# A change to a kernel

A Trainium2 kernel in raw Bass for eight cores. Each change is traced through the code before it is run; then its result is given, and at the end why.

## The inputs

From the reference program:

~~~python
kernel_name = 'mk_adaln_attn_ffn_d1_seqx_r4_9bdb05'
~~~

The reference program's inputs, by name, type and shape, before any split over the cores:

~~~text
x: float32 [4, 512, 512]
cond_2048: float32 [4, 512]
L0_cond_W_ih: float32 [512, 1536]
L0_cond_W_hh: float32 [512, 1536]
L0_cond_b_ih: float32 [1536]
L0_cond_b_hh: float32 [1536]
L0_attn_w_q_a: float32 [512, 384]
L0_attn_q_a_ln: float32 [384]
L0_attn_w_q_b: float32 [384, 3072]
L0_attn_w_kv_a: float32 [512, 192]
L0_attn_kv_a_ln: float32 [128]
L0_attn_w_kv_b: float32 [128, 4096]
L0_attn_w_out: float32 [2048, 512]
L0_cond2_rms_weight: float32 [512]
L0_cond2_Wk: float32 [512, 512]
L0_cond2_Wo: float32 [512, 512]
L0_cond2_ln_gamma: float32 [512]
L0_cond2_ln_beta: float32 [512]
L0_ffn_W_up: float32 [2048, 512]
L0_ffn_W_gate: float32 [2048, 512]
L0_ffn_W_down: float32 [512, 2048]
~~~

## The kernel

This version passes the check below. Parts that the changes do not touch are left out, as marked.

~~~python
from contextlib import ExitStack
import concourse.bass as bass
import numpy as np
from concourse import mybir
F32 = mybir.dt.float32
F16 = mybir.dt.float16
BF16 = mybir.dt.bfloat16
ACT = mybir.ActivationFunctionType
ALU = mybir.AluOpType
AX_X = mybir.AxisListType.X
NCORES = 8
P = 128
B, T, D = 4, 512, 512
HALVES = NCORES // B
C = D // P
NT = T // P
NH = 16
QL, KL = 384, 128
DN, DR, DV = 128, 64, 128
# ... lines 20 to 22 left out
TO = T // HALVES
NO = TO // P
NBLK, BLK = 8, T // 8
QSCALE = float(1.0 / np.sqrt(DN + DR))
RMS_EPS = 1e-6
TERN_EPS = 1e-8
UP = 64.0
# ... lines 30 to 36 left out
HALF_P = P // 2
WIDTHS = (P, HALF_P)
TILES = [(0, P)] + [(start, HALF_P) for start in range(P, T, HALF_P)]
UNITS = [(q, tuple(range(h, h + P // width))) for q, (_, width) in enumerate(TILES) for h in range(0, NH, P // width)]
NU = len(UNITS)
FIRST = [next(g for g, unit in enumerate(UNITS) if unit[0] == q) for q in range(len(TILES))]
FIRST_UNIT = {P: 13, HALF_P: 12}
LATENT = {P: dict(q=(1, 2, 3), kv=(4, 5), keep_q=3, keep_kv=5, squares=(4, 6), keys=7, sums=(7, 8), mean=8, diagonal=9,
                  spread=11, scale=11, parts=12, rows=13),
          HALF_P: dict(q=(1, 1, 2), kv=(2, 3), keep_q=2, keep_kv=3, squares=(3, 4), keys=5, sums=(7, 7), mean=7,
                       diagonal=8, spread=10, scale=10, parts=11, rows=12)}
PACE = {P: 3, HALF_P: 6}
PHASES = {P: dict(project_rope=1, project=1, copy_q=1, rotate=2, scores_latent=6, scores_rope=6, row_max=6, exponent=7,
                  normalise=7, turn_probs=9, copy_probs=9, values=11, copy_o=11, output=14),
          HALF_P: dict(project_rope=1, project=1, copy_q=1, rotate=1, scores_latent=4, scores_rope=5, row_max=5,
                       exponent=6, normalise=6, turn_probs=8, copy_probs=8, values=12, copy_o=12, output=15)}
SPLIT_PHASES = dict(low_q=2, low_probs=9)
SPLIT = len(TILES) - 2
# ... lines 55 to 63 stand in the diff
def flat(x):
    return x.rearrange("p a b -> p (a b)")
def rope_leads(g):
    return len(UNITS[g][1]) > 1 or UNITS[g][1][0] % 2 == 0
def ropes_until(g):
    return sum(rope_leads(i) for i in range(g + 1))
def background():
    parts = {}
    at = 0
    for g, (q, _) in enumerate(UNITS[:FIRST[-1]]):
        pace = TILES[q][1]
        if g == FIRST[q]:
            at = max(at, sum(TILES[q]) + FIRST_UNIT[pace])
        before_last = q == len(TILES) - 2
        phases = {**PHASES[pace], **(SPLIT_PHASES if before_last else AT_END[pace].get(FIRST[q + 1] - g, {}))}
        for name, phase in phases.items():
            parts.setdefault(at + phase, []).append((name, g))
        if g + 1 in FIRST:
            parts.setdefault(at + phases["output"], []).append(("add_attention", g))
            parts.setdefault(at + phases["output"] + 1, []).append(("sum_blocks", g))
        at += PACE[pace]
    late = {part for step, names in parts.items() if step >= T for part in names}
    assert late == {(name, FIRST[-1] - 1) for name in ("values", "copy_o", "output", "add_attention", "sum_blocks")}
    return {step: names for step, names in parts.items() if step < T}
def key_chunks(q):
    end = sum(TILES[q])
    return [(k, min(P, end - k * P)) for k in range((end + P - 1) // P)]
def build(nc, a):
    tern_scratch = nc.dram_tensor("tern_scratch", [3, P, C * F], F16, kind="Internal").ap()
    with ExitStack() as ctx:
        def sem(name):
            return ctx.enter_context(nc.semaphore(name))
        def sb(stack, name, shape, dt=F32):
            return stack.enter_context(nc.sbuf_tensor(name, shape, dt))
        bank = [ctx.enter_context(nc.psum_tensor(f"bank{i}", [P, 512], F32)) for i in range(8)]
        ident = sb(ctx, "ident", [P, P])
# ... lines 100 to 111 left out
        with ExitStack() as st:
            recurrence_and_attention(nc, a, tern_scratch, sem, lambda *r: sb(st, *r), bank, ident, ones, minus_half,
                                     x1_t, block_parts, w_scale, late, tern, ld_tern, mix_w, small, ld_small)
        with ExitStack() as st:
            mixing_and_expert(nc, a, sem, lambda *r: sb(st, *r), bank, ident, ones, minus_half, x1_t, block_parts, w_scale,
                              tern, ld_tern, mix_w, small, ld_small)
def recurrence_and_attention(nc, a, tern_scratch, sem, sb, bank, ident, ones, minus_half, x1_t, block_parts, w_scale, late,
# ... lines 119 to 128 left out
    wqk = wqk_mem[:].bitcast(F16).rearrange("p (h s n) -> p h s n", h=NH, s=2)
# ... lines 130 to 144 left out
    prob, prob_t = (fold_flat[:, i * 2 * T:(i + 1) * 2 * T].rearrange("p (s n) -> p s n", s=2) for i in range(2))
# ... lines 146 to 157 left out
    kv_rows = x_t[:, 2].rearrange("p (k n) -> p k n", k=NT)
# ... lines 159 to 163 left out
    rope = sb("rope", [P, T])
    rope_q = sb("rope_q", [P, 2, T])
# ... lines 166 to 177 left out
    q_t = sb("q_t", [P, 2, P])
    q_rot = sb("q_rot", [P, 2, P])
    split_q = flat(q_t[:]).bitcast(F16).rearrange("p (i s n) -> p i s n", i=2, s=2)
    split_prob = flat(prob_t).bitcast(F16).rearrange("p (i s n) -> p i s n", i=2, s=2)
    split_kv = raw[:, 0].bitcast(F16).rearrange("p (s n) -> p s n", s=2)
    split_rows = raw[:, 1].bitcast(F16).rearrange("p (s k n) -> p s k n", s=2, k=NT)
    negmax = sb("negmax", [P, 2])
# ... lines 185 to 190 stand in the diff
        return n_bank if g > FIRST[-1] and (g - FIRST[-1]) % 2 else s_bank
    ld_whh = [sem(f"ld_whh{c}") for c in range(C)]
    ld_wih = [sem(f"ld_wih{c}") for c in range(C)]
    ld_x = [sem("ld_x_first"), sem("ld_x_rest")]
    ld_const = sem("ld_const")
    ld_att = sem("ld_att")
# ... lines 197 to 214 left out
    keys_high, keys_low, q_low, probs_low = sem("keys_high"), sem("keys_low"), sem("q_low"), sem("probs_low")
# ... lines 216 to 225 left out
    rope_mm, rot_done, proj_mm, q_copied = sem("rope_mm"), sem("rot_done"), sem("proj_mm"), sem("q_copied")
    s_mm, max_done, exp_done, inv_done, norm_done = (sem("s_mm"), sem("max_done"), sem("exp_done"), sem("inv_done"),
                                                     sem("norm_done"))
    tr_mm, pt_done, pv_mm, o_done, y_mm, x1_done = (sem("tr_mm"), sem("pt_done"), sem("pv_mm"), sem("o_done"),
                                                    sem("y_mm"), sem("x1_done"))
    GI_STEP = 2
    N_GI = 2 * GC * (NT - 1)
# ... lines 233 to 239 left out
    START = {start + width: q for q, (start, width) in enumerate(TILES[:-1])}
    def latent_at(t):
        for end, q in START.items():
            phases = LATENT[TILES[q][1]]
# ... lines 244 to 247 left out
    def vector_has_work(t):
# ... lines 249 to 251 left out
        head, k = divmod(t - FOLD_STEP, FOLD_PACE)
        if 0 <= head < NH and (k != 1 or head % 2 == 0):
            return True
        _, r, phases = latent_at(t)
        return r is not None and r in [phases[name] for name in ("keep_q", "keep_kv", "mean", "diagonal", "scale", "parts")]
# ... lines 257 to 268 left out
    with nc.Block() as block:
        @block.sync
        def _(sp):
# ... lines 272 to 312 left out
            sp.wait_ge(r_and_s, 2 * T)
            sp.wait_ge(n_put, T)
            sp.wait_ge(rz_put, T)
# ... lines 316 to 318 left out
        def _(pe):
# ... lines 320 to 338 left out
            def fold_vo(head, half):
                if half == 0 and head == 0:
                    pe.wait_ge(gi_kept, GC * (NT - 1))
                elif half == 0:
                    pe.wait_ge(vo_out, head)
                cols = slice(half * D // 2, half * D // 2 + D // 2)
# ... lines 345 to 373 left out
            def latent_q(q, m):
                start, width = TILES[q]
                if m == 0:
# ... lines 377 to 382 left out
                    elif q > SPLIT:
                        pe.wait_ge(q_low, FIRST[q] - SPLIT_UNIT)
                    else:
                        pe.wait_ge(q_copied, FIRST[q])
# ... lines 387 to 393 left out
            def latent_kv(q, i):
                start, width = TILES[q]
                if i == 0 and q > 0:
                    pe.wait_ge(rot_done, FIRST[q])
# ... lines 398 to 404 left out
            def square_sums(q, half):
                width = TILES[q][1]
                pe.wait_ge(sq_done, 2 * q + 1 + half)
                if half == 0:
                    if q > 0:
                        pe.wait_ge(o_done, FIRST[q])
                    else:
                        pe.wait_ge(limit_step, 1)
                for m in ((0, 1), (2,))[half]:
                    pe.matmul(o_bank[0:width, 0:1], lat_sq[:, m, 0:width], ones[:, 0:1], start=(m == 0),
                              stop=(m == QC - 1))
                if half == 1:
# ... lines 417 to 425 left out
            def spread_keys(q):
                width = TILES[q][1]
                pe.wait_ge(raw_done, 3 * q + 3)
                pe.matmul(rope_bank[:, 2 * P:2 * P + width], dup[:], k_turned[:, 0:width], start=True, stop=True
                          ).then_inc(dup_mm, 1)
            def value_rows(q):
                start, width = TILES[q]
                pe.wait_ge(lat_done, 4 * q + 1)
                if q > SPLIT:
                    pe.wait_ge(probs_low, FIRST[q] - SPLIT_UNIT)
                elif q > 0:
                    pe.wait_ge(pt_done, FIRST[q])
                first, end = start // P * P, start + width
                pe.transpose(turn_bank[0:end - first, 0:P], kv_t[:, first:end], ident[:]).then_inc(kvr_mm, 1)
            def project_rope(g):
                q, heads = UNITS[g]
                width = TILES[q][1]
                if g == FIRST[q]:
                    pe.wait_ge(krot_done, q + 1)
# ... lines 445 to 470 stand in the diff
            def scores_latent(g):
                q, _ = UNITS[g]
                start, width = TILES[q]
                end = start + width
                if q >= SPLIT:
                    pe.wait_ge(q_low, g - SPLIT_UNIT + 1)
                    if g == FIRST[q]:
                        pe.wait_ge(keys_low, 2 * (q - SPLIT) + 3)
                else:
                    pe.wait_ge(q_copied, g + 1)
                if g > FIRST[-1]:
                    pe.wait_ge(exp_done, g - 1)
                elif g > 0:
                    pe.wait_ge(exp_done, g)
                if q >= SPLIT:
                    for n, (w, part) in enumerate(PRODUCTS):
                        pe.matmul(score_bank(g)[:, 0:end], split_q[:, g % 2, w], split_kv[:, part, 0:end],
                                  start=(n == 0), stop=False, skip_group_check=True)
                    return
                pe.matmul(score_bank(g)[:, 0:end], q_t[:, g % 2], kv_t[:, 0:end], start=True, stop=False,
                          skip_group_check=True)
            def scores_rope(g):
                q, _ = UNITS[g]
                start, width = TILES[q]
                end, mask = start + width, sum(w for w in WIDTHS if w > width)
                pe.wait_ge(rot_done, g + 1)
                pe.matmul(score_bank(g)[:, start:end], ident_bf[:], causal[:, mask:mask + width], start=False, stop=False,
                          skip_group_check=True)
                pe.matmul(score_bank(g)[:, 0:end], q_rot[:, g % 2], k_rot[:, 0:end], start=False, stop=True,
                          skip_group_check=True).then_inc(s_mm, 1)
            def turn_probs(g):
                q, _ = UNITS[g]
                pe.wait_ge(norm_done, g + 1)
                if g == FIRST[q]:
                    if q >= SPLIT:
                        pe.wait_ge(keys_low, 2 * (q - SPLIT) + 4)
                    else:
                        pe.wait_ge(kvr_done, q + 1)
                if g == NU - 1:
                    pe.wait_ge(exp_done, g)
                elif g > SPLIT_UNIT:
                    pe.wait_ge(probs_low, g - SPLIT_UNIT)
                elif g > 0:
                    pe.wait_ge(pt_done, g)
                for k, rows in key_chunks(q):
                    tr = pe.transpose(turned_bank(g)[0:rows, k * P:k * P + P], prob[:, g % 2, k * P:k * P + rows], ident[:])
                tr.then_inc(tr_mm, 1)
            def values(g):
                q, _ = UNITS[g]
                if q >= SPLIT:
                    pe.wait_ge(probs_low, g - SPLIT_UNIT + 1)
                else:
                    pe.wait_ge(pt_done, g + 1)
                if g == FIRST[q]:
                    pe.wait_ge(lat_done, 4 * q + 4)
                else:
                    pe.wait_ge(o_done, g)
# ... lines 528 to 533 stand in the diff
                                           stop=(k == len(chunks) - 1 and n == 2))
                    mm.then_inc(pv_mm, 1)
                    return
                for k, rows in chunks:
                    mm = pe.matmul(o_bank[:, 0:P], kv_rows[0:rows, k, :], prob_t[0:rows, g % 2, k * P:k * P + P],
                                   start=(k == 0), stop=(k == len(chunks) - 1))
                mm.then_inc(pv_mm, 1)
            def output(g):
                q, heads = UNITS[g]
                width = TILES[q][1]
                pe.wait_ge(o_done, g + 1)
                if g == FIRST[q] and q > 0:
                    pe.wait_ge(x1_done, q)
                for i, head in enumerate(heads):
                    for c in range(C):
                        for n, (w, part) in enumerate(PRODUCTS):
                            mm = pe.matmul(y_bank[:, c * width:c * width + width], wvo[:, head, w, c * P:c * P + P],
                                           o_parts[:, g % 2, part, i * width:i * width + width],
                                           start=(head == 0 and c == 0 and n == 0),
                                           stop=(head == NH - 1 and c == C - 1 and n == 2), skip_group_check=True)
                mm.then_inc(y_mm, 1)
# ... lines 555 to 557 left out
            def between(t):
# ... lines 559 to 561 left out
                if 0 <= head < NH:
                    if k == 0:
                        fold_qk(head)
                    elif k < 3:
# ... lines 566 to 569 left out
                q, r, phases = latent_at(t)
                if r is not None:
                    for m in range(QC):
                        if r == phases["q"][m]:
                            latent_q(q, m)
                    for i in range(2):
                        if r == phases["kv"][i]:
                            latent_kv(q, i)
                    if r == phases["keys"]:
                        spread_keys(q)
                    for i in range(2):
                        if r == phases["sums"][i]:
                            square_sums(q, i)
                    if r == phases["spread"]:
                        spread_rms(q)
                    if r == phases["rows"]:
                        value_rows(q)
                for name, g in parts_at.get(t, ()):
                    if name == "output":
                        output(g)
                    elif name == "values":
                        values(g)
                    elif name == "turn_probs":
                        turn_probs(g)
                    elif name == "scores_latent":
                        scores_latent(g)
                    elif name == "scores_rope":
                        scores_rope(g)
                    elif name == "project":
                        project(g)
                    elif name == "project_rope" and rope_leads(g):
                        project_rope(g)
            busy = set(range(GI_STEP, GI_STEP + N_GI))
            busy.update(FOLD_STEP + FOLD_PACE * head + k for head in range(NH) for k in range(3))
            for at, parts in parts_at.items():
# ... lines 605 to 611 stand in the diff
            for c in range(C):
                pe.wait_ge(ld_wih[c], 16)
                for g, out in enumerate((q_bank, y_bank, s_bank)):
                    for k in range(C):
                        m = g * C + k
                        mm = pe.matmul(out[:, k * P:k * P + P], w_ih[:, c, m * P:m * P + P], x_t[:, c, 0:P],
# ... lines 618 to 623 left out
            for t in range(T):
                between(t)
                if t not in busy:
                    if t > 0:
                        pe.wait_ge(turned, 3 * t)
                    stay_warm(rz_bank[0:1, 2 * P:4 * P], w_high[:, 0, 0:2 * P], WARM)
                step(t)
            last = len(TILES) - 1
# ... lines 632 to 646 stand in the diff
            value_rows(last)
            first = FIRST[-1]
            def projections(g):
                if rope_leads(g):
# ... lines 651 to 673 stand in the diff
        def _(act):
            def split_high(c):
                act.wait_ge(ld_whh[c], 16)
                act.activation(w_high[:, c], w_raw[:, c], ACT.Copy).then_inc(w_split[0], 1)
            def split_low(c):
                act.wait_ge(w_split[1], c + 1)
                act.activation(w_low[:, c], w_raw[:, c], ACT.Copy, scale=LOW).then_inc(w_split[2], 1)
            def keep_gate_input(i):
                tile, m = divmod(i, GC)
                act.wait_ge(gi_mm, GATES + i - GC + 1)
                act.activation(gate_in[:, m, tile * P:tile * P + P], (rope_bank, s_bank)[i % 2][:, 0:P], ACT.Identity,
                               scale=UP * (2 if m >= 2 * C else 1), bias=in_bias[:, m:m + 1]).then_inc(gi_kept, 1)
            def step(t):
                act.wait_ge(r_pre, t + 1)
                act.activation(n_coef[:, :, 3], pre[:, 0], ACT.Tanh, scale=0.5 / UP).then_inc(r_and_s, 1)
                act.wait_ge(z_pre, t + 1)
                act.activation(h_coef[:, :, 2], pre[:, 1], ACT.Tanh, scale=-0.5 / UP).then_inc(z_gate, 1)
                act.wait_ge(n_pre, t + 1)
                act.activation(h_arg[:, :, 1:4:2], n_sum[:, :, 5].unsqueeze(2).to_broadcast([P, C, 2]), ACT.Tanh,
                               scale=0.5 / UP).then_inc(n_gate, 1)
                if t + 1 < T:
                    put_rz(t + 1)
            def keep_state(t):
                act.wait_ge(h_done, 2 * t + 3)
                if t + 1 < T:
                    act.activation(h_arg[:, :, 0:3:2], h_full[:, :, 4].unsqueeze(2).to_broadcast([P, C, 2]), ACT.Copy,
                                   scale=1.0 / UP).then_inc(h_put, 1)
                    put_n(t + 1)
                act.wait_ge(h_low, t + 2)
                act.activation(hist[:, :, :, t].rearrange("p s c -> p c s"), h_parts[:, :, 4:6], ACT.Copy
                               ).then_inc(h_kept, 1)
            def put_n(t):
                act.activation(n_terms[:, :, 5], gate_in[:, 2 * C:, t], ACT.Copy).then_inc(n_put, 1)
            def put_rz(t):
                act.activation(turn_cells[:, :, 0], gi_cells[:, :, t], ACT.Copy).then_inc(rz_put, 1)
# ... lines 709 to 713 left out
            def split_latent_weights(i):
                c = i % C
                act.wait_ge(ld_lat_w[i // C], 16)
                if i < C:
                    act.activation(w_qa[:, 0, c], qa_raw[:, c], ACT.Copy, scale=UP).then_inc(lat_w_high, 1)
                else:
                    act.activation(w_kva[:, 0, c], kva_raw[:, c], ACT.Copy, scale=UP).then_inc(lat_w_high, 1)
            def squares(q, i):
# ... lines 722 to 725 left out
                ms = slice(0, QC) if i == 0 else slice(QC, QC + 1)
                act.activation(lat_sq[:, ms, 0:width], lat_raw[:, ms, 0:width], ACT.Square).then_inc(sq_done, 1)
            def keep_keys(q):
                start, width = TILES[q]
                act.wait_ge(dup_mm, q + 1)
                act.activation(k_rot[:, start:start + width], rope_bank[:, 2 * P:2 * P + width], ACT.Copy
                               ).then_inc(krot_done, 1)
            def keep_value_rows(q):
                rows = key_chunks(q)[-1][1]
                act.wait_ge(kvr_mm, q + 1)
                if q > 0:
                    act.wait_ge(pv_mm, FIRST[q])
                if q >= SPLIT:
                    act.activation(split_rows[0:rows, 0, NT - 1, :], turn_bank[0:rows, 0:P], ACT.Copy
                                   ).then_inc(keys_high, 1)
                    return
                act.activation(kv_rows[0:rows, TILES[q][0] // P, :], turn_bank[0:rows, 0:P], ACT.Copy
                               ).then_inc(kvr_done, 1)
            def copy_q(g):
                act.wait_ge(proj_mm, g + 1)
# ... lines 746 to 752 stand in the diff
                act.wait_ge(max_done, g + 1)
                if g >= 2:
                    act.wait_ge(tr_mm, g - 1)
                act.activation(prob[:, g % 2, 0:end], score_bank(g)[:, 0:end], ACT.Exp, bias=negmax[:, g % 2:g % 2 + 1],
                               accum_out=row_sum[:, g % 2:g % 2 + 1]).then_inc(exp_done, 1)
            def keys_before(i):
                act.wait_ge(tern_done, 2 * NPIECE)
                act.wait_ge((lat_done, kvr_done)[i], (4 * SPLIT, SPLIT)[i])
                if i == 0:
                    act.activation(split_kv[:, 0, 0:SPLIT_KEYS], kv_t[:, 0:SPLIT_KEYS], ACT.Copy).then_inc(keys_high, 1)
                else:
                    act.activation(split_rows[:, 0, 0:SPLIT_KEYS // P], kv_rows[:, 0:SPLIT_KEYS // P], ACT.Copy
                                   ).then_inc(keys_high, 1)
            def new_keys(q):
                start, width = TILES[q]
                act.activation(split_kv[:, 0, start:start + width], kv_t[:, start:start + width], ACT.Copy
                               ).then_inc(keys_high, 1)
            def query_high(q):
                width = TILES[q][1]
                act.wait_ge(lat_done, 4 * q + 4)
                act.activation(q_parts[:, 0, :, 0:width], q_lat[:, :, 0:width], ACT.Copy).then_inc(qlat_high, 1)
            def output_high(g):
                act.wait_ge(pv_mm, g + 1)
                if g >= 2:
                    act.wait_ge(y_mm, g - 1)
                act.activation(o_parts[:, g % 2, 0], o_bank[:, 0:P], ACT.Copy).then_inc(o_high, 1)
            def copy_probs(g):
                chunks = key_chunks(UNITS[g][0])
                act.wait_ge(tr_mm, g + 1)
                if g >= 2:
                    act.wait_ge(pv_mm, g - 1)
# ... lines 784 to 789 stand in the diff
                    k, rows = part
                    cp = act.activation(out[0:rows, k * P:k * P + P], turn_bank[0:rows, k * P:k * P + P], ACT.Copy)
                cp.then_inc(pt_done, 1)
            def between(t):
                if 0 <= (k := t - GI_STEP) < N_GI and k % 2 == 1:
                    keep_gate_input(GC + k // 2)
                head, k = divmod(t - FOLD_STEP, FOLD_PACE)
                if 0 <= head < NH:
                    if k == 0:
# ... lines 799 to 801 left out
                        act.activation(wqk[:, head, 0], q_bank[:, 0:QL], ACT.Copy, scale=UP).then_inc(qk_high, 1)
                    elif k == 1 and head % 2 == 0:
                        pair = head // 2
                        act.wait_ge(ld_rope[pair % 2], pair // 2 * 16 + 16)
                        act.activation(w_rope[:, pair, 0], w_rope_in[:, pair % 2], ACT.Copy, scale=UP
                                       ).then_inc(rope_high, 1)
                    elif k == 2:
                        act.wait_ge(vo_mm, head + 1)
                        act.activation(wvo[:, head, 0], rope_bank[:], ACT.Copy, scale=UP).then_inc(vo_high, 1)
# ... lines 811 to 815 left out
                if 0 <= i < 2 * C and k == 0:
                    act.wait_ge(ld_mix, 16 * (i + 1))
                    act.activation(mix_w[i // C][:, i % C, 0], mix_in, ACT.Copy, scale=UP).then_inc(mix_high, 1)
                if 0 <= t - SPLIT_STEP < 2:
                    keys_before(t - SPLIT_STEP)
                q, r, phases = latent_at(t)
# ... lines 822 to 833 left out
                for name, g in parts_at.get(t, ()):
# ... lines 835 to 838 left out
                    elif name == "exponent":
                        exponent(g)
                    elif name == "copy_q":
                        copy_q(g)
# ... lines 843 to 849 left out
            act.activation(n_terms[:, :, 0], state_bias[:, 2 * C:], ACT.Copy, scale=UP)
            act.wait_ge(bias_step, 4)
            act.wait_ge(gi_mm, 1)
            for m in range(C):
                kept = act.activation(gate_in[:, m, 0:P], q_bank[:, m * P:m * P + P], ACT.Identity, scale=UP,
                                      bias=in_bias[:, m:m + 1])
            kept.then_inc(gi_first, 1)
            act.activation(h_arg[:, :, 0:3:2], h0[:].unsqueeze(2).to_broadcast([P, C, 2]), ACT.Copy).then_inc(h_put, 1)
# ... lines 858 to 860 left out
            for t in range(T):
# ... lines 862 to 864 left out
            last = len(TILES) - 1
            output_high(FIRST[-1] - 1)
            for i in range(2):
                squares(last, i)
            keep_keys(last)
            query_high(last)
            new_keys(last)
# ... lines 872 to 886 stand in the diff
            act.wait_ge(blocks_summed, NBLK)
            act.activation(block_parts[:, 0], block_t[:], ACT.Copy).then_inc(blocks_high, 1)
        @block.vector
        def _(dve):
            def split_rest(c):
                dve.wait_ge(w_split[0], c + 1)
                dve.tensor_tensor(w_raw[:, c], w_raw[:, c], w_high[:, c], ALU.subtract).then_inc(w_split[1], 1)
            def keep_first_inputs(g, bank):
                cells = slice(g * C, g * C + C)
                return dve.scalar_tensor_tensor(
                    gate_in[:, cells, 0:P], bank[:].rearrange("p (k n) -> p k n", k=C), UP * (2 if g == 2 else 1),
                    in_bias[:, cells].unsqueeze(2).to_broadcast([P, C, P]), ALU.mult, ALU.add)
            def step(t):
# ... lines 900 to 904 left out
                dve.transpose(turn[:, 0, :, 1:33], rz_bank[:, 0:P]).then_inc(turned, 1)
                dve.transpose(turn[:, 1, 0:C // 2, 1:33], rz_bank[:, P:P + HALF_P]).then_inc(turned, 1)
                gate(0, r_pre)
                dve.transpose(turn[:, 1, C // 2:, 1:33], rz_bank[:, P + HALF_P:2 * P]).then_inc(turned, 1)
# ... lines 909 to 919 left out
                dve.tensor_tensor(h_parts[:, :, 4], h_full[:, :, 4], h_parts[:, :, 5], ALU.subtract).then_inc(h_low, 1)
            def keep_latents(q, i):
                start, width = TILES[q]
                dve.wait_ge(lat_mm, 2 * q + (0 if i == 0 else 1) + 1)
                if i == 0:
                    dve.tensor_scalar(lat_raw[:, 0:QC, 0:width],
                                      q_bank[:, 0:QL].rearrange("p (m n) -> p m n", m=QC)[:, :, 0:width],
                                      1.0 / (UP * UP), None, ALU.mult).then_inc(raw_done, 1)
# ... lines 928 to 933 left out
            def split_latent_weights(i):
# ... lines 935 to 939 left out
                else:
                    dve.scalar_tensor_tensor(w_kva[:, 1, c], kva_raw[:, c], UP, w_kva[:, 0, c], ALU.mult, ALU.subtract
                                             ).then_inc(lat_w_out, 1)
            def mean_squares(q):
                rows = TILES[q][1]
                dve.wait_ge(ss_mm, q + 1)
                for i, width in enumerate((QL, KL)):
                    dve.tensor_scalar(rms[0:rows, i:i + 1], o_bank[0:rows, i:i + 1], 1.0 / width, RMS_EPS, ALU.mult,
                                      ALU.add).then_inc(ms_done, 1)
            def rms_on_diagonal(q):
                width = TILES[q][1]
                dve.wait_ge(rms_done, q + 1)
                for i in range(2):
                    dve.tensor_scalar(rms_diag[0:width, i, 0:width], ident[0:width, 0:width], rms[0:width, i:i + 1], None,
# ... lines 954 to 962 left out
            def query_low(q):
                width = TILES[q][1]
                dve.wait_ge(qlat_high, q + 1)
                dve.tensor_tensor(q_parts[:, 1, :, 0:width], q_lat[:, :, 0:width], q_parts[:, 0, :, 0:width],
                                  ALU.subtract).then_inc(qlat_parts, 1)
            def rotate(g):
                q, heads = UNITS[g]
                start, width = TILES[q]
                dve.wait_ge(rope_mm, ropes_until(g))
                if g >= 2:
                    dve.wait_ge(s_mm, g - 1)
                for i, head in enumerate(heads):
# ... lines 975 to 981 stand in the diff
                dve.wait_ge(keys_high, i + 1)
                if i == 0:
                    out, whole, high = split_kv[:, 1, 0:SPLIT_KEYS], kv_t[:, 0:SPLIT_KEYS], split_kv[:, 0, 0:SPLIT_KEYS]
                else:
                    out, whole, high = (split_rows[:, 1, 0:SPLIT_KEYS // P], kv_rows[:, 0:SPLIT_KEYS // P],
                                        split_rows[:, 0, 0:SPLIT_KEYS // P])
                dve.tensor_tensor(out, whole, high, ALU.subtract).then_inc(keys_low, 1)
            def low_new_keys(q):
                start, width = TILES[q]
                dve.wait_ge(keys_high, 2 * (q - SPLIT) + 3)
                dve.tensor_tensor(split_kv[:, 1, start:start + width], kv_t[:, start:start + width],
                                  split_kv[:, 0, start:start + width], ALU.subtract).then_inc(keys_low, 1)
            def low_new_rows(q):
                rows = key_chunks(q)[-1][1]
                dve.wait_ge(keys_high, 2 * (q - SPLIT) + 4)
                dve.tensor_tensor(split_rows[0:rows, 1, NT - 1, :], turn_bank[0:rows, 0:P],
# ... lines 998 to 1006 stand in the diff
                low = dve.tensor_tensor(split_prob[:, g % 2, 1, 0:whole], turned_bank(g)[:, 0:whole],
                                        split_prob[:, g % 2, 0, 0:whole], ALU.subtract)
                if rows < P:
                    low = dve.tensor_tensor(split_prob[0:rows, g % 2, 1, k * P:k * P + P],
                                            turn_bank[0:rows, k * P:k * P + P],
                                            split_prob[0:rows, g % 2, 0, k * P:k * P + P], ALU.subtract)
                low.then_inc(probs_low, 1)
            def row_max(g):
                end = sum(TILES[UNITS[g][0]])
                dve.wait_ge(s_mm, g + 1)
                dve.tensor_reduce(negmax[:, g % 2:g % 2 + 1], score_bank(g)[:, 0:end], AX_X, ALU.max, negate=True
                                  ).then_inc(max_done, 1)
            def normalise(g):
                end = sum(TILES[UNITS[g][0]])
# ... lines 1021 to 1023 left out
                dve.tensor_scalar(prob[:, g % 2, 0:end], prob[:, g % 2, 0:end], row_inv[:, g % 2:g % 2 + 1], None,
                                  ALU.mult).then_inc(norm_done, 1)
            def copy_o(g):
                dve.wait_ge(o_high, g + 1)
                dve.tensor_tensor(o_parts[:, g % 2, 1], o_bank[:, 0:P], o_parts[:, g % 2, 0], ALU.subtract
                                  ).then_inc(o_done, 1)
            def add_attention(q):
                start, width = TILES[q]
                dve.wait_ge(y_mm, FIRST[q + 1] if q + 1 < len(TILES) else NU)
                dve.scalar_tensor_tensor(x1_t[:, :, start:start + width],
                                         y_bank[:, 0:C * width].rearrange("p (c n) -> p c n", c=C), 1.0 / UP,
                                         x1_t[:, :, start:start + width], ALU.mult, ALU.add).then_inc(x1_done, 1)
            def ternary(j):
                if j > 0:
                    i, half = divmod(j - 1, 2)
                    at = slice(half * HALF_TW, half * HALF_TW + HALF_TW)
# ... lines 1040 to 1043 left out
                    dve.scalar_tensor_tensor(tern_piece[i % 2][:, at], raw[:, i % 2, at], limits[:, 0, w:w + 1],
                                             below[(j - 1) % 2], ALU.is_gt, ALU.subtract).then_inc(tern_done, 1)
                if j < 2 * NPIECE:
                    i, half = divmod(j, 2)
# ... lines 1048 to 1057 left out
            def sum_blocks(q):
                start, width = TILES[q]
                dve.wait_ge(x1_done, q + 1)
                for n in range(NBLK):
                    if start < n * BLK + BLK <= start + width:
                        dve.tensor_reduce(block_t[:, :, n:n + 1], x1_t[:, :, n * BLK:n * BLK + BLK], AX_X, ALU.add
                                          ).then_inc(blocks_summed, 1)
            def between(t):
                head, k = divmod(t - FOLD_STEP, FOLD_PACE)
                if 0 <= head < NH:
                    if k == 0:
                        dve.wait_ge(qk_high, head + 1)
                        dve.scalar_tensor_tensor(wqk[:, head, 1], q_bank[:, 0:QL], UP, wqk[:, head, 0], ALU.mult,
                                                 ALU.subtract).then_inc(qk_out, 1)
                    elif k == 1 and head % 2 == 0:
                        pair = head // 2
                        dve.wait_ge(rope_high, pair + 1)
                        dve.scalar_tensor_tensor(w_rope[:, pair, 1], w_rope_in[:, pair % 2], UP, w_rope[:, pair, 0],
                                                 ALU.mult, ALU.subtract).then_inc(rope_out, 1)
                    elif k == 2:
                        dve.wait_ge(vo_high, head + 1)
                        dve.scalar_tensor_tensor(wvo[:, head, 1], rope_bank[:], UP, wvo[:, head, 0], ALU.mult,
                                                 ALU.subtract).then_inc(vo_out, 1)
# ... lines 1081 to 1095 left out
                if 0 <= i < 2 * C and k in (1, 2):
                    cols = slice((k - 1) * D // 2, k * D // 2)
# ... lines 1098 to 1103 left out
                q, r, phases = latent_at(t)
# ... lines 1105 to 1139 left out
            for x, value in ((n_coef[:, :, 0], 0.0), (n_coef[:, :, 1:3], 1.0), (n_coef[:, :, 4:6], 1.0), (n_bank[:], 0.0),
                             (h_coef[:, :, 0], 0.0), (h_coef[:, :, 1], -1.0), (h_coef[:, :, 3], 1.0),
                             (h_coef[:, :, 4], UP / 2), (h_coef[:, :, 5], 1.0), (h_coef[:, :, 6], 1.0 / LOW),
                             (h_coef[:, :, 7], 0.0), (h_parts[:], 0.0), (rz_bank[:], 0.0)):
# ... lines 1144 to 1151 left out
            for cells in (slice(0, 2 * C), slice(2 * C, GC)):
                dve.tensor_scalar(in_bias[:, cells], in_bias[:, cells], UP, None, ALU.mult).then_inc(bias_step, 1)
            dve.wait_ge(cleared, 1)
            dve.tensor_scalar(h_parts[:, :, 6], h0[:], UP / LOW, None, ALU.mult)
            dve.tensor_scalar(h_parts[:, :, 5], h0[:], UP, None, ALU.mult).then_inc(h_done, 1)
            dve.wait_ge(h_done, 1)
            dve.scalar_tensor_tensor(h_parts[:, :, 4], h0[:], UP, h_parts[:, :, 5], ALU.mult, ALU.subtract
# ... lines 1159 to 1166 left out
            kept.then_inc(gi_first, 1)
            for t in range(T):
                step(t)
                between(t)
            last = len(TILES) - 1
            copy_o(FIRST[-1] - 1)
# ... lines 1173 to 1199 stand in the diff
            add_attention(last)
            sum_blocks(last)
            dve.wait_ge(blocks_high, 1)
            dve.tensor_tensor(block_parts[:, 1], block_t[:], block_parts[:, 0], ALU.subtract)
        @block.gpsimd
        def _(pool):
# ... lines 1206 to 1214 left out
            def roots(q):
                rows = TILES[q][1]
                pool.wait_ge(ms_done, 2 * q + 2)
                pool.tensor_tensor(rms[0:rows], rms[0:rows], minus_half[0:rows, 0:1].to_broadcast([rows, 2]), ALU.pow
# ... lines 1219 to 1237 left out
def mixing_and_expert(nc, a, sem, sb, bank, ident, ones, minus_half, x1_t, block_parts, w_scale, tern, ld_tern, mix_w,
# ... lines 1239 to 1279 left out
    with nc.Block() as block:
# ... lines 1281 to 1287 left out
        def _(pe):
# ... lines 1289 to 1327 left out
            def expand(e):
                up, gate = bank[4 + 2 * (e % 2)], bank[5 + 2 * (e % 2)]
                for w, weights, out in ((0, up_w, up), (1, gate_w, gate)):
                    if e == 0:
                        pe.wait_ge(ld_tern[w], 16)
                    for half, part in enumerate((x_hi, x_lo)):
                        for c in range(C):
                            if e == 0 and w == 0:
                                pe.wait_ge((xhi_done, xlo_done)[half], c + 1)
# ... lines 1337 to 1339 left out
            def contract(e):
                for half, part in enumerate((h_hi, h_lo)):
                    pe.wait_ge((hhi_done, hlo_done)[half], e + 1)
# ... lines 1343 to 1357 left out
        def _(act):
            act.wait_ge(keys_mm, 1)
            act.activation(key_terms[:, :, 0, :], keys_bank[:, 0:C * NBLK].rearrange("p (c n) -> p c n", c=C), ACT.Square,
                           scale=1.0 / UP).then_inc(key_sq, 1)
            act.wait_ge(proj_mm, 1)
            act.activation(flat(proj_t[:]), proj_bank[:, 0:C * NBLK], ACT.Copy, scale=1.0 / UP).then_inc(proj_copied, 1)
# ... lines 1364 to 1371 left out
            for e in range(FT):
# ... lines 1373 to 1380 left out
                act.activation(h_hi[:, e % 2, :], hid[:, e % 2, :], ACT.Copy).then_inc(hhi_done, 1)
        @block.vector
        def _(dve):
# ... lines 1384 to 1429 left out
            for q in range(NO):
                dve.tensor_scalar(rstd_diag[:, q], ident[:], rstd[:, q:q + 1], None, ALU.mult).then_inc(diag_done, 1)
# ... lines 1432 to 1437 left out
            for c in range(C):
                dve.wait_ge(xhi_done, c + 1)
                dve.scalar_tensor_tensor(x_lo[:, c, :], xc[:, c, :], beta_t[:, c:c + 1], x_hi[:, c, :], ALU.add,
                                         ALU.subtract).then_inc(xlo_done, 1)
# ... lines 1442 to 1461 left out
def _tables():
    eye = np.eye(P, dtype=np.float32)
    half = np.arange(P) % DR
# ... lines 1465 to 1478 left out
def kernel(x, cond_2048, L0_cond_W_ih, L0_cond_W_hh, L0_cond_b_ih, L0_cond_b_hh, L0_attn_w_q_a, L0_attn_q_a_ln,
# ... lines 1480 to 1490 left out
    def gate_cols(w):
        rows = w.shape[0]
# ... lines 1493 to 1495 left out
    def state_cols(w):
        rows = w.shape[0]
# ... lines 1498 to 1528 left out
    def own(core):
        b, half = divmod(core, HALVES)
# ... lines 1531 to 1544 left out
~~~

## The check

Each version is built for the chip and then run in the instruction-level simulator with its race detector on. The run must end, and the outputs must be finite and agree with the reference within bounds. A version can fail by a data race, a semaphore race, a deadlock, NaN or inf, wrong values, a read of memory that it has not written, or a refusal by the build. The simulator fills memory that was never written with NaN and refuses most reads of bytes that still belong to an earlier tile. The race detector takes semaphore waits and drains, with what follows from them, as order. Queue order serves between TensorE's matmuls and transposes, except in the row-tile case below; on another engine it does not order a compute instruction's write after an earlier compute instruction's read, whatever the distance. It also counts as data races, when nothing orders them, two engines on one PSUM bank and 32-partition quadrant, reads included; two matmuls from different row tiles of one tiling mode into one bank and quadrant; and two Pool instructions in which different Q7 cores both read or both write the same 16 partitions, the cores being counted from each operand's start partition. A wait on an engine's compute instruction covers its earlier compute instructions. Most reads of SBUF or PSUM bytes last written under another tensor's name are refused, padding included.

## Change 1, to the kernel above

~~~diff
--- before.py
+++ after.py
@@ -55,9 +55,9 @@
 SPLIT_UNIT = FIRST[SPLIT]
 SPLIT_KEYS = TILES[SPLIT][0]
 SPLIT_STEP = SPLIT_KEYS + HALF_P - 1
-AT_END = {P: {}, HALF_P: {2: dict(output=14), 1: dict(values=14, copy_o=14, output=17)}}
+AT_END = {P: {}, HALF_P: {2: dict(output=14), 1: dict(values=14, copy_o=14, output=16)}}
 WARM = 4
-WARM_LATENTS = (14, 6)
+WARM_LATENTS = (8, 6)
 WARM_DRAIN = 8
 WARM_MIX = (4, 24, 8, 6)
 HALF_TW = TW // 2
@@ -185,6 +185,10 @@
     row_sum = sb("row_sum", [P, 2])
     row_inv = sb("row_inv", [P, 2])
     rz_bank, n_bank, y_bank, q_bank, s_bank, turn_bank, rope_bank, o_bank = bank
+    def q_col(g):
+        return (g - FIRST[-1]) % 2 * P if g >= FIRST[-1] else 0
+    def rope_col(g):
+        return (g - FIRST[-1]) % 2 * HALF_P if g >= FIRST[-1] else 0
     def turned_bank(g):
         return score_bank(g - 1) if g == NU - 1 else turn_bank
     def score_bank(g):
@@ -445,26 +449,31 @@
                     pe.wait_ge(qlat_parts, q + 1)
                     if q == 0:
                         pe.wait_ge(rope_out, NH // 2)
+                elif q == len(TILES) - 1:
+                    pe.wait_ge(rot_done, g - 1)
                 else:
                     pe.wait_ge(rot_done, g)
                 for i in range(max(len(heads) // 2, 1)):
+                    col = rope_col(g) + i * width
                     for m in range(QC):
                         for n, (w, part) in enumerate(PRODUCTS):
-                            mm = pe.matmul(rope_bank[:, i * width:i * width + width],
+                            mm = pe.matmul(rope_bank[:, col:col + width],
                                            w_rope[:, heads[0] // 2 + i, w, m * P:m * P + P], q_parts[:, part, m, 0:width],
                                            start=(m == 0 and n == 0), stop=(m == QC - 1 and n == 2))
                 mm.then_inc(rope_mm, 1)
             def project(g):
                 q, heads = UNITS[g]
                 width = TILES[q][1]
-                if g > FIRST[q] and q >= SPLIT:
+                if g > FIRST[-1]:
+                    pe.wait_ge(q_low, g - 1 - SPLIT_UNIT)
+                elif g > FIRST[q] and q >= SPLIT:
                     pe.wait_ge(q_low, g - SPLIT_UNIT)
                 elif g > FIRST[q]:
                     pe.wait_ge(q_copied, g)
                 for i, head in enumerate(heads):
                     for m in range(QC):
                         for n, (w, part) in enumerate(PRODUCTS):
-                            mm = pe.matmul(q_bank[:, i * width:i * width + width], wqk[:, head, w, m * P:m * P + P],
+                            mm = pe.matmul(q_bank[:, q_col(g) + i * width:q_col(g) + i * width + width], wqk[:, head, w, m * P:m * P + P],
                                            q_parts[:, part, m, 0:width], start=(m == 0 and n == 0),
                                            stop=(m == QC - 1 and n == 2))
                 mm.then_inc(proj_mm, 1)
@@ -528,6 +537,8 @@
                 chunks = key_chunks(q)
                 if q >= SPLIT:
                     for k, rows in chunks:
+                        if g == NU - 1 and k == NT // 2:
+                            pe.wait_ge(probs_low, g - SPLIT_UNIT + 2)
                         for n, (w, part) in enumerate(PRODUCTS):
                             mm = pe.matmul(o_bank[:, 0:P], split_rows[0:rows, w, k, :],
                                            split_prob[0:rows, g % 2, part, k * P:k * P + P], start=(k == 0 and n == 0),
@@ -605,7 +616,9 @@
                 if any(name in ("project", "scores_latent", "scores_rope", "values", "output") for name, _ in parts):
                     busy.add(at)
             for end in START:
-                busy.update(range(end + 1, end + LATENT[TILES[START[end]][1]]["kv"][1] + 1))
+                phases = LATENT[TILES[START[end]][1]]
+                busy.update(range(end + 1, end + phases["kv"][1] + 1))
+                busy.update(end + r for r in (*phases["sums"], phases["spread"]))
             pe.wait_ge(cleared, 1)
             pe.wait_ge(filled, 2)
             pe.wait_ge(ld_x[0], 16)
@@ -632,15 +645,15 @@
             def warm(count):
                 stay_warm(rz_bank[0:1, 0:2 * P], wqk[:, 0, 0, 0:2 * P], count)
             pe.wait_ge(turned, 3 * T)
-            values(FIRST[-1] - 1)
             for m in range(QC):
                 latent_q(last, m)
+            values(FIRST[-1] - 1)
             for i in range(2):
                 latent_kv(last, i)
-            output(FIRST[-1] - 1)
             spread_keys(last)
             for half in range(2):
                 square_sums(last, half)
+            output(FIRST[-1] - 1)
             warm(WARM_LATENTS[0])
             spread_rms(last)
             warm(WARM_LATENTS[1])
@@ -651,23 +664,22 @@
                     project_rope(g)
                 project(g)
             projections(first)
+            projections(first + 1)
             for v in range(first, NU):
                 scores_latent(v)
                 scores_rope(v)
                 if v >= first + 2:
                     values(v - 2)
-                if v + 1 < NU:
-                    projections(v + 1)
-                    if v >= first + 1:
-                        turn_probs(v - 1)
-                    if v >= first + 2:
-                        output(v - 2)
-            turn_probs(NU - 2)
-            output(NU - 3)
+                if v + 2 < NU:
+                    projections(v + 2)
+                if first + 1 <= v:
+                    turn_probs(v - 1)
+                if v >= first + 2:
+                    output(v - 2)
             turn_probs(NU - 1)
             values(NU - 2)
+            output(NU - 2)
             values(NU - 1)
-            output(NU - 2)
             output(NU - 1)
             warm(WARM_DRAIN)
         @block.scalar
@@ -746,7 +758,8 @@
                 if g >= 2:
                     act.wait_ge(s_mm, g - 1)
                 split = UNITS[g][0] >= SPLIT
-                act.activation(split_q[:, g % 2, 0] if split else q_t[:, g % 2], q_bank[:, 0:P], ACT.Copy,
+                act.activation(split_q[:, g % 2, 0] if split else q_t[:, g % 2],
+                               q_bank[:, q_col(g):q_col(g) + P], ACT.Copy,
                                scale=QSCALE / UP).then_inc(q_copied, 1)
             def exponent(g):
                 end = sum(TILES[UNITS[g][0]])
@@ -784,6 +797,10 @@
                 whole = [k for k, rows in chunks if rows == P]
                 part = chunks[-1] if chunks[-1][1] < P else None
                 out = split_prob[:, g % 2, 0] if UNITS[g][0] >= SPLIT else prob_t[:, g % 2]
+                if g == NU - 1:
+                    for half in (slice(0, T // 2), slice(T // 2, T)):
+                        act.activation(out[:, half], turned_bank(g)[:, half], ACT.Copy).then_inc(pt_done, 1)
+                    return
                 if whole:
                     cp = act.activation(out[:, 0:len(whole) * P], turned_bank(g)[:, 0:len(whole) * P], ACT.Copy)
                 if part:
@@ -872,15 +889,15 @@
             keep_value_rows(last)
             first = FIRST[-1]
             copy_q(first)
+            copy_q(first + 1)
             for v in range(first, NU):
-                if v + 1 < NU:
-                    if v >= first + 2:
-                        output_high(v - 2)
-                    copy_q(v + 1)
+                if v >= first + 2:
+                    output_high(v - 2)
+                if v + 2 < NU:
+                    copy_q(v + 2)
                 exponent(v)
                 if v >= first + 1:
                     copy_probs(v - 1)
-            output_high(NU - 3)
             copy_probs(NU - 1)
             output_high(NU - 2)
             output_high(NU - 1)
@@ -975,7 +992,8 @@
                     rows = slice(head % 2 * DR, head % 2 * DR + DR)
                     for j in range(2):
                         mul = dve.tensor_tensor(q_rot[j * DR:j * DR + DR, g % 2, i * width:i * width + width],
-                                                rope_bank[rows, i // 2 * width:i // 2 * width + width],
+                                                rope_bank[rows, rope_col(g) + i // 2 * width:
+                                                          rope_col(g) + i // 2 * width + width],
                                                 rope_q[rows, j, start:start + width], ALU.mult)
                 mul.then_inc(rot_done, 1)
             def low_keys_before(i):
@@ -998,9 +1016,16 @@
                                   split_rows[0:rows, 0, NT - 1, :], ALU.subtract).then_inc(keys_low, 1)
             def low_q(g):
                 dve.wait_ge(q_copied, g + 1)
-                dve.scalar_tensor_tensor(split_q[:, g % 2, 1], q_bank[:, 0:P], QSCALE / UP, split_q[:, g % 2, 0], ALU.mult,
-                                         ALU.subtract).then_inc(q_low, 1)
+                dve.scalar_tensor_tensor(split_q[:, g % 2, 1], q_bank[:, q_col(g):q_col(g) + P], QSCALE / UP,
+                                         split_q[:, g % 2, 0], ALU.mult, ALU.subtract).then_inc(q_low, 1)
             def low_probs(g):
+                if g == NU - 1:
+                    for half in range(2):
+                        cols = slice(half * T // 2, half * T // 2 + T // 2)
+                        dve.wait_ge(pt_done, g + 1 + half)
+                        dve.tensor_tensor(split_prob[:, g % 2, 1, cols], turned_bank(g)[:, cols],
+                                          split_prob[:, g % 2, 0, cols], ALU.subtract).then_inc(probs_low, 1)
+                    return
                 dve.wait_ge(pt_done, g + 1)
                 chunks = key_chunks(UNITS[g][0])
                 whole, (k, rows) = sum(rows == P for _, rows in chunks) * P, chunks[-1]
@@ -1173,27 +1198,29 @@
             for i in range(3):
                 keep_latents(last, i)
             mean_squares(last)
-            add_attention(last - 1)
             rms_on_diagonal(last)
             scale_latents(last)
             query_low(last)
             low_new_keys(last)
             low_new_rows(last)
-            sum_blocks(last - 1)
             first = FIRST[-1]
             rotate(first)
             low_q(first)
+            rotate(first + 1)
+            low_q(first + 1)
+            add_attention(last - 1)
             for v in range(first, NU):
                 row_max(v)
-                if v + 1 < NU:
-                    if v >= first + 2:
-                        copy_o(v - 2)
-                    rotate(v + 1)
-                    low_q(v + 1)
+                if v >= first + 2:
+                    copy_o(v - 2)
+                if v + 2 < NU:
+                    rotate(v + 2)
+                    low_q(v + 2)
                 normalise(v)
                 if v >= first + 1:
                     low_probs(v - 1)
-            copy_o(NU - 3)
+                if v == first:
+                    sum_blocks(last - 1)
             low_probs(NU - 1)
             copy_o(NU - 2)
             copy_o(NU - 1)
~~~

### Trace

1. Hunks in order.
 - AT_END: output phase 17→16 for a tile's last unit. WARM_LATENTS 14→8, rz_bank warm matmuls only.
 - New `q_col`, `rope_col`: from unit FIRST[-1] on, q_bank columns alternate 0/128 and rope_bank columns 0/64.
 - project_rope, project: new columns, waits on rot_done and q_low one unit looser in the last tile.
 - values: extra wait on probs_low for the last unit at k=2.
 - busy: more steps marked.
 - PE tail: values(FIRST[-1]-1) and output(FIRST[-1]-1) moved, projections run two ahead.
 - copy_q, rotate, low_q: new read columns of q_bank and rope_bank.
 - copy_probs, low_probs: last unit in two halves, two increments of pt_done and of probs_low.
 - ACT and DVE tails: two ahead, add_attention and sum_blocks moved.

2. Constants. TILES is (0,128) then six 64-wide tiles from 128 to 448, so seven. Tile 0 has 16 units, the others 8 each: NU=64, FIRST=[0,16,24,32,40,48,56]. SPLIT=5, SPLIT_UNIT=48, and the last tile's units are 56..63, two heads each, so `rope_leads` holds for all of them.

3. AT_END. The last unit of a 64-wide tile before SPLIT has values and copy_o at 14 and output at 16, with add_attention at 16 and sum_blocks at 17. `output` still waits `pe.wait_ge(o_done, g + 1)` and add_attention waits y_mm, so the earlier step is covered by semaphores. Unit 55 belongs to q=5, which takes SPLIT_PHASES instead, so the assert on the late set is unaffected. The handling of the name order within a DVE step is left out.

4. Does the moved PE tail hang? latent_q(6,0) has `pe.wait_ge(q_low, FIRST[q] - SPLIT_UNIT)` = 8, met by low_q(55), which does not depend on values(55). values(55) then feeds output_high(55) and copy_o(55), both first in their tails. square_sums(6,0) waits o_done 56, given by copy_o(55). output(55) follows, and its y_mm of 56 releases add_attention(5), which DVE reaches after low_q(57). PE needs nothing from add_attention until output(56), `pe.wait_ge(x1_done, q)` = 6, issued in trip v=58. No cycle here.

5. Loop waits, first trip v=56. PE: scores_latent(56) needs q_low 9 and exp_done 56; scores_rope(56) needs rot_done 57; projections(58) need rot_done 57 and q_low 58-1-48=9. DVE: row_max(56) needs s_mm 57; rotate(58) needs s_mm 57 and the rope matmul of 58; low_q(58) needs q_copied 59. ACT: copy_q(58) needs proj_mm 59 and s_mm 57, then exponent(56). All producers come earlier in their queues.

6. Middle trip v=59. values(57) needs probs_low 10, which is low_probs(57), done in DVE trip 58; it also needs o_done 57, copy_o(56), in trip 58. projections(61) need rot_done 60 and q_low 12, from rotate(59) and low_q(59) in DVE trip 57. turn_probs(58) needs norm_done 59 and probs_low 10. output(57) needs o_done 58, copy_o(57), in DVE trip 59 after row_max(59), whose scores are already issued. No cycle.

7. End. turn_probs(63) waits norm_done 64 and exp_done 63 and writes `score_bank(62)`, which is s_bank. copy_probs(63) raises pt_done to 64 and then 65; low_probs(63) waits `g + 1 + half` = 64, 65. probs_low stands at 15 after unit 62 and reaches 16 and 17; values(63) waits 16, then at k=2 `g - SPLIT_UNIT + 2` = 17. The counts fit, and the two halves are 256 columns, chunks 0-1 and 2-3.
 Does the ACT copy of half 1 meet the DVE read of half 0 in the same s_bank? ACT issues half 1 at once after half 0; DVE starts on pt_done 64, which half 0 alone gives. ACT then reads s_bank columns 256:512 while DVE reads columns 0:256, all 128 partitions, with nothing between them. The Trainium skill's page on PSUM states that ScalarE-read with VectorE-read on one bank and quadrant collides, disjoint columns included. This is a first conflict.

8. Now the double columns. Question: is project_rope(57) ordered with rotate(56)? PE issues project_rope(56), project(56), project_rope(57), project(57). For g=57 the new branch is `pe.wait_ge(rot_done, g - 1)` = 56, met by rotate(55). It writes rope_bank columns 64:128. rotate(56) is released by `dve.wait_ge(rope_mm, ropes_until(g))`, the increment of project_rope(56), and by s_mm 55; it reads rope_bank columns 0:64. Neither waits for the other. Bytes are disjoint, but both are in one 2 KiB bank. The matmul writes partitions 0..127; rotate reads rows 0:64 and 64:128. PE write and DVE read share bank and quadrants unordered.

9. Same for q_bank. project(57) waits `pe.wait_ge(q_low, g - 1 - SPLIT_UNIT)` = 8, already met by low_q(55). It writes q_bank columns 128:256. copy_q(56) waits proj_mm 57 and s_mm 55, then reads q_bank columns 0:128; low_q(56) reads them after q_copied 57. No wait puts project(57) after either read. The removed wait was q_low 9, which ordered them. A matmul on all 128 partitions thus shares q_bank with a ScalarE read and a VectorE read.

10. Could an intermediate wait order them by chance? Between project(56) and project(57) PE has only the two waits above, 56 and 8, both satisfied earlier. The reads in turn need nothing from unit 57. The later pair project(58)/copy_q(57) is no tighter: project(58) needs q_low 9, i.e. low_q(56), not low_q(57). Does `start=True` of unit 57 hurt unit 56's values? Its group is closed and only bits are cleared, so the data stays; values are not the fault.

11. Weighing. Semaphore counts close with no deadlock, and operands stay inside their tensors (q_col+128 ≤ 256, rope_col+64 ≤ 128). The PSUM accesses of steps 8 and 9 are unordered on every schedule and come first, at units 56 and 57; step 7 adds another at unit 63. The forecast is a data race, a PSUM bank conflict on rope_bank or q_bank.

Verdict before the run: it fails with a data race (chance of passing: 3 in 100).

### Result

The version failed with a data race.

~~~text
PsumBankConflict: PSUM bank conflict (core 0): DVE READ(bank6) and the earlier PE WRITE(bank6) both use PSUM bank 6, partitions 0-31, and nothing orders them: the earlier instruction is PE instruction #36971 and engine DVE is only synchronized with PE instructions through #36944.
Prior Instruction I-39500 :  PE Matmult out=[dt.float32@bank6_set+64:[[512, 128], [1, 64]]] in=[dt.float16@parts_mem_set+256:[[1280, 128], [1, 64]], dt.float16@w_rope_set+1408:[[6144, 128], [1, 128]]] start_tensor_calc=False stop_tensor_calc=True tile_size=(128, 128) tile_position=(0, 0)  update:S[rope_mm]++1
Current Instruction I-57779 : DVE TensorTensor wait:S[s_mm]>=55 out=[dt.float32@q_rot_set:[[256, 64], [1, 64]]] in=[dt.float32@bank6_set:[[512, 64], [1, 64]], dt.float32@rope_q_set+448:[[1024, 64], [1, 64]]] op=AluOpType.mult 
~~~

## Trying a fix

Step 8 names this fault: the PE write at bank6+64 is `project_rope(57)`, and the DVE read, waiting `s_mm` 55, is `rotate(56)`. Steps 9 and 7 give the same slip on `q_bank` and on `s_bank` in the last unit. Each needs separate banks or a wait.

~~~diff
--- before.py
+++ after.py
@@ -186,10 +186,10 @@
     row_inv = sb("row_inv", [P, 2])
     rz_bank, n_bank, y_bank, q_bank, s_bank, turn_bank, rope_bank, o_bank = bank
-    def q_col(g):
-        return (g - FIRST[-1]) % 2 * P if g >= FIRST[-1] else 0
+    def query_bank(g):
+        return rz_bank if g > FIRST[-1] and (g - FIRST[-1]) % 2 else q_bank
     def rope_col(g):
         return (g - FIRST[-1]) % 2 * HALF_P if g >= FIRST[-1] else 0
-    def turned_bank(g):
-        return score_bank(g - 1) if g == NU - 1 else turn_bank
+    def turned_bank(g, k=0):
+        return score_bank(g - 1) if g == NU - 1 and k < NT // 2 else turn_bank
     def score_bank(g):
         return n_bank if g > FIRST[-1] and (g - FIRST[-1]) % 2 else s_bank
@@ -450,6 +450,4 @@
                     if q == 0:
                         pe.wait_ge(rope_out, NH // 2)
-                elif q == len(TILES) - 1:
-                    pe.wait_ge(rot_done, g - 1)
                 else:
                     pe.wait_ge(rot_done, g)
@@ -474,5 +472,5 @@
                     for m in range(QC):
                         for n, (w, part) in enumerate(PRODUCTS):
-                            mm = pe.matmul(q_bank[:, q_col(g) + i * width:q_col(g) + i * width + width], wqk[:, head, w, m * P:m * P + P],
+                            mm = pe.matmul(query_bank(g)[:, i * width:i * width + width], wqk[:, head, w, m * P:m * P + P],
                                            q_parts[:, part, m, 0:width], start=(m == 0 and n == 0),
                                            stop=(m == QC - 1 and n == 2))
@@ -523,5 +521,8 @@
                     pe.wait_ge(pt_done, g)
                 for k, rows in key_chunks(q):
-                    tr = pe.transpose(turned_bank(g)[0:rows, k * P:k * P + P], prob[:, g % 2, k * P:k * P + rows], ident[:])
+                    if g == NU - 1 and k == NT // 2:
+                        pe.wait_ge(probs_low, g - SPLIT_UNIT)
+                    tr = pe.transpose(turned_bank(g, k)[0:rows, k * P:k * P + P], prob[:, g % 2, k * P:k * P + rows],
+                                      ident[:])
                 tr.then_inc(tr_mm, 1)
             def values(g):
@@ -760,5 +761,5 @@
                 split = UNITS[g][0] >= SPLIT
                 act.activation(split_q[:, g % 2, 0] if split else q_t[:, g % 2],
-                               q_bank[:, q_col(g):q_col(g) + P], ACT.Copy,
+                               query_bank(g)[:, 0:P], ACT.Copy,
                                scale=QSCALE / UP).then_inc(q_copied, 1)
             def exponent(g):
@@ -800,5 +801,6 @@
                 if g == NU - 1:
                     for half in (slice(0, T // 2), slice(T // 2, T)):
-                        act.activation(out[:, half], turned_bank(g)[:, half], ACT.Copy).then_inc(pt_done, 1)
+                        act.activation(out[:, half], turned_bank(g, half.start // P)[:, half], ACT.Copy
+                                       ).then_inc(pt_done, 1)
                     return
                 if whole:
@@ -1017,5 +1019,5 @@
             def low_q(g):
                 dve.wait_ge(q_copied, g + 1)
-                dve.scalar_tensor_tensor(split_q[:, g % 2, 1], q_bank[:, q_col(g):q_col(g) + P], QSCALE / UP,
+                dve.scalar_tensor_tensor(split_q[:, g % 2, 1], query_bank(g)[:, 0:P], QSCALE / UP,
                                          split_q[:, g % 2, 0], ALU.mult, ALU.subtract).then_inc(q_low, 1)
             def low_probs(g):
@@ -1024,5 +1026,5 @@
                         cols = slice(half * T // 2, half * T // 2 + T // 2)
                         dve.wait_ge(pt_done, g + 1 + half)
-                        dve.tensor_tensor(split_prob[:, g % 2, 1, cols], turned_bank(g)[:, cols],
+                        dve.tensor_tensor(split_prob[:, g % 2, 1, cols], turned_bank(g, half * NT // 2)[:, cols],
                                           split_prob[:, g % 2, 0, cols], ALU.subtract).then_inc(probs_low, 1)
                     return
~~~

`rot_done` g orders `rope_bank`. Odd queries use `rz_bank`, free after `turned` 3 * T, and the `q_low` wait covers reuse two units later. The last unit's halves lie in `s_bank` and `turn_bank`, the latter after `probs_low` 15. Recounting both tails finds every producer earlier in its queue. The remaining risk is a left-out use of `rz_bank`, or another tail conflict that this one hid. Chance of passing: 85 in 100.

The patched version passed the check.

The run confirms that waits and banks as patched leave no conflict the check sees; nothing ran on a chip. This cures the fault. No run tested the `query_bank` or `turned_bank` hunk alone. The overlap of `project_rope(57)` with `rotate(56)` is given up, so the alternating `rope_col` columns now buy none. The first half's copy must also come after `probs_low` 15, since `tr_mm` counts once, after all four transposes.

## Why change 1 failed

The check's rule decides: two engines on one PSUM bank and quadrant need an order, whichever bytes they touch. Before the change the waits on `rot_done` g and `q_low` g - 48 gave it for the last tile's later units, and the last unit's copy was finished before `low_probs` read.

A chip would be harmed where the accesses overlap: the Trainium skill's page on PSUM says a TensorE write against a VectorE read in one bank and quadrant raises PSUM_COLLISION, disjoint columns included, and readers mostly get wrong data (not run).

The trace in hindsight. The forecast was right. Step 8 decided it, giving the wait values of both sides: `rot_done` 56 for the write, `s_mm` 55 for the read. Recounted and confirmed: 64 units, FIRST[-1] 56, `q_low` 8 at `project(57)`, `pt_done` 64 and 65, `probs_low` 16 and 17. Step 3 leaves the order of names within a DVE step open, its lines being left out. The failing run settles step 8 alone; the `q_bank` pairs of step 9 and the `s_bank` pair of step 7 follow from the code, but no message names them. The patched version has neither: odd units after 56 use `rz_bank`, and the last unit's halves lie in `s_bank` and `turn_bank`. It also keeps the reordered tail, which settles the hang question of steps 4 to 6 for that version.

To carry over. When a change double-buffers a PSUM tile by columns inside one bank and loosens the wait by one unit, check bank and quadrant, not bytes: the write of the next unit must still be ordered after the other engines' reads of the previous one, or go to another bank or another quadrant.
